# A change to a kernel

A Trainium2 kernel in raw Bass. Each change is traced through the code before it is run; then its result is given, and at the end why.

## The inputs

From the reference program:

~~~python
kernel_name = 'mk_vit_tower_cls_d1_tok_img768_r4_ca2e52'
~~~

The reference program's inputs, by name, type and shape:

~~~text
x: float32 [16, 3, 128, 128]
cls_tok: float32 [1, 1, 192]
L0_tok_pl_w: float32 [192, 3, 16, 16]
L0_tok_pl_b: float32 [192]
L0_tok_pl_dw: float32 [192, 1, 3, 3]
L0_tok_pl_pw: float32 [192, 192, 1, 1]
L0_tok_pl_pwb: float32 [192]
L0_tok_pg_w1: float32 [192, 768, 1, 1]
L0_tok_pg_b1: float32 [192]
L0_tok_pg_dw: float32 [192, 1, 3, 3]
L0_tok_pg_pw: float32 [192, 192, 1, 1]
L0_tok_pg_pwb: float32 [192]
L0_tok_pg_w2: float32 [192, 192, 1, 1]
L0_tok_pg_b2: float32 [192]
L0_tok_alpha: float32 [1, 192, 1, 1]
L0_tok_f1_dw: float32 [192, 1, 3, 3]
L0_tok_f1_pw: float32 [192, 192, 1, 1]
L0_tok_f1_pwb: float32 [192]
L0_tok_f2_dw: float32 [192, 1, 3, 3]
L0_tok_f2_pw: float32 [192, 192, 1, 1]
L0_tok_f2_pwb: float32 [192]
L0_tok_f3_dw: float32 [192, 1, 3, 3]
L0_tok_f3_pw: float32 [192, 192, 1, 1]
L0_tok_f3_pwb: float32 [192]
L0_tok_ln_g: float32 [192]
L0_tok_ln_b: float32 [192]
L0_tok_cls: float32 [1, 1, 192]
L0_attn_gamma: float32 [192]
L0_attn_beta: float32 [192]
L0_attn_w_qkv: float32 [2304, 192]
L0_attn_w_out: float32 [192, 768]
L0_attn_b_out: float32 [192]
L0_attn_sparsity: float32 []
L0_ffn_router_w: float32 [8, 192]
L0_ffn_Wg: float32 [8, 768, 192]
L0_ffn_Wu: float32 [8, 768, 192]
L0_ffn_Wd: float32 [8, 192, 768]
~~~

## The kernel

This version passes the check below. Parts that the changes do not touch are left out, as marked.

~~~python
from contextlib import ExitStack
import concourse.bass as bass
from concourse import mybir
F32 = mybir.dt.float32
F32R = mybir.dt.float32r
BF16 = mybir.dt.bfloat16
I32 = mybir.dt.int32
U32 = mybir.dt.uint32
ALU = mybir.AluOpType
ACT = mybir.ActivationFunctionType
AX = mybir.AxisListType
B, C, IMG, PATCH = 16, 3, 128, 16
G = IMG // PATCH
S = G * G
D = 192
HD = D // 2
NP_ = B * S
NT = NP_ + 2 * B
BH = B // 2
HALF = NP_ // 2
KC = C * PATCH * PATCH // 128
HEADS, DH = 12, 64
INNER = HEADS * DH
KEYS = S + 2
TT = 9
E, HID = 8, 4 * D
HC = HID // 128
EPS = 1e-5
ROWS = [128] * 8 + [NT - NP_]
FREE0, FREE1 = 16512, 229344
PL_B, PL_PWB, PG_B1, PG_PWB, PG_B2, ALPHA, F1_PWB, F2_PWB = range(8)
F3_PWB, LN_G, LN_B, GAMMA, BETA, B_OUT, CLS0, CLS1 = range(8)
DW_PL, DW_PG, DW_F1, DW_F2, DW_F3 = range(5)
PW_PL, PW_PG, PW_G2, PW_F1, PW_F2, PW_F3 = range(6)
BLOCKS = [(0, 3, 384), (3, 3, 384), (6, 3, NT - 768)]
def build_tower(nc, patches, plw, w1t, haar, ident_d, vecs_d, dws_d, pws_d, rows_d, sparsity, wqkv_d, wout_d,
                router_d, iota_d, wgu_d, wd_d, out):
    ctx = ExitStack()
    with ctx:
        o_scr = nc.dram_tensor("o_scratch", (NT, INNER), F32, kind="Internal").ap()
        plan = {}
        def place(zone, name, shape, dt):
            n = 1
            for k in shape[1:]:
                n *= k
            n *= 2 if dt == BF16 else 4
            at = (plan[zone] + 31) // 32 * 32
            plan[zone] = at + n
            assert plan[zone] <= FREE1, (name, plan[zone])
            return nc.alloc_sbuf_tensor_at(name, list(shape), dt, offset=at)
        def sem(name):
            return ctx.enter_context(nc.semaphore(name))
        def due(v):
            return not (isinstance(v, int) and v <= 0)
        plan["kept"] = FREE0
        ident = place("kept", "ident", [128, 128], F32)
        ones = place("kept", "ones", [128, 128], F32)
        rows = place("kept", "rows", [128, 6, D], F32)
        H = place("kept", "H", [128, TT, D], F32)
        vecs = place("kept", "vecs", [HD, 8, 2], F32)
        dws = place("kept", "dws", [HD, 2, 5, 9], F32)
        router = place("kept", "router", [128, 2, E], F32)
        iota = place("kept", "iota", [128, E], F32)
        gate = place("kept", "gate", [HD, 4, 2], F32)
        bn = place("kept", "bn", [128, TT, 6], F32)
        mv = place("kept", "mv", [128, TT, 2], F32)
        rstd = place("kept", "rstd", [128, 4, TT], F32)
        wsum = place("kept", "wsum", [128, 2, 96], F32)
        wabs = place("kept", "wabs", [128, 2], F32)
        wscale = place("kept", "wscale", [128, 8], F32)
        qrank = place("kept", "qrank", [128, 4], F32)
        thr = place("kept", "thr", [128, TT], I32)
        cand = place("kept", "cand", [128, TT], I32)
        biti = place("kept", "biti", [128, TT], I32)
        bitf = place("kept", "bitf", [128, TT], F32)
        hitb = place("kept", "hitb", [128, TT], I32)
        cnt = place("kept", "cnt", [128, TT], F32)
        junk = place("kept", "junk", [128, 2, INNER], BF16)
        logit = place("kept", "logit", [128, TT, E], F32)
        top8 = place("kept", "top8", [128, TT, 8], F32)
        idx8 = place("kept", "idx8", [128, TT, 8], U32)
        idxf = place("kept", "idxf", [128, TT, 2], F32)
        topw = place("kept", "topw", [128, 4, TT], F32)
        wsel = place("kept", "wsel", [128, 2, TT, E], F32)
        wE = place("kept", "wE", [128, TT, E], F32)
        Tqkv = place("kept", "Tqkv", [HD, 2, 3 * INNER], F32R)
        Tout = place("kept", "Tout", [128, HC, D], F32R)
        W0 = plan["kept"]
# ... lines 89 to 101 left out
        pws = place("tok", "pws", [HD, 6, 2, D], F32)
        wq_raw = place("tok", "wq_raw", [HD, 2, 3 * INNER], F32)
        wo_raw = place("tok", "wo_raw", [128, HC, D], F32)
        neg1 = place("tok", "neg1", [128, 3 * INNER], F32)
        plan["att"] = W0
        Z = place("att", "Z", [128, TT, D], F32)
        AB = place("att", "AB", [128, TT, D], F32)
        XH = place("att", "XH", [HD, 2, NT], F32R)
        XL = place("att", "XL", [HD, 2, NT], F32R)
        QKT = place("att", "QKT", [128, 12, NT], F32)
# ... lines 112 to 120 left out
        O = place("att", "O", [128, TT, INNER], F32)
        plan["out"] = W0
        OA = place("out", "OA", [128, TT, INNER], F32)
        OH = place("out", "OH", [128, HC, NT], F32R)
        OL = place("out", "OL", [128, HC, NT], F32R)
# ... lines 126 to 130 left out
        X6 = place("moe", "X6", [128, TT, 256], F32)
        XFh = place("moe", "XFh", [128, 2, NT], F32R)
        XFl = place("moe", "XFl", [128, 2, NT], F32R)
        raw_b = place("moe", "raw_b", [128, 2 * HID], F32)
        raw_d = place("moe", "raw_d", [128, HC, D], F32)
# ... lines 136 to 144 left out
        PS = ctx.enter_context(nc.psum_tensor("PS", [128, 8, 512], F32))
# ... lines 146 to 151 left out
        pads_zero, h8_zero = sem("pads_zero"), sem("h8_zero")
        fold_done, fold_copied = sem("fold_done"), sem("fold_copied")
        tanh_done, gate_done = sem("tanh_done"), sem("gate_done")
        job_done, job_copied = sem("job_done"), sem("job_copied")
        tap_done, mix_done = sem("tap_done"), sem("mix_done")
        wsum_ready, wmean_ready, wmean_read = sem("wsum_ready"), sem("wmean_ready"), sem("wmean_read")
        dve_done = sem("dve_done")
        var_ready, std_ready = sem("var_ready"), sem("std_ready")
        abs_in, abs_done = sem("abs_in"), sem("abs_done")
        sel1_step, sel2_step = sem("sel1_step"), sem("sel2_step")
        masked1, xT_done, xh_done, xl_done = (sem(n) for n in ("masked1", "xT_done", "xh_done", "xl_done"))
        qk_done, qk_copied_a, qk_copied_d = sem("qk_done"), sem("qk_copied_a"), sem("qk_copied_d")
        qkb_ready, xb_ready = sem("qkb_ready"), sem("xb_ready")
        scores_done, v_done, pT_done, pv_done = (sem(n) for n in ("scores_done", "v_done", "pT_done", "pv_done"))
        max_done, shifted, exp_done = sem("max_done"), sem("shifted"), sem("exp_done")
        pT_copied, v_copied, recip_done, o_ready = (sem(n) for n in ("pT_copied", "v_copied", "recip_done", "o_ready"))
        o_stored = [sem("o_stored0"), sem("o_stored1")]
        masked2, oT_done, oh_done, ol_done = (sem(n) for n in ("masked2", "oT_done", "oh_done", "ol_done"))
        proj_done, proj_added = sem("proj_done"), sem("proj_added")
# ... lines 171 to 178 left out
        JOBS = [("loc", 0), ("loc", 1), ("g", 0), ("g", 1), (PW_PL, 0), (PW_PL, 1), (PW_PG, 0), (PW_PG, 1),
                (PW_G2, 0), (PW_G2, 1), (PW_F1, 0), (PW_F1, 1), (PW_F2, 0), (PW_F2, 1), (PW_F3, 0), (PW_F3, 1)]
        DWS = [(DW_PL, 0), (DW_PL, 1), (DW_PG, 0), (DW_PG, 1), (DW_F1, 0), (DW_F1, 1), (DW_F2, 0), (DW_F2, 1),
# ... lines 182 to 185 left out
        def window(pad, m, h, dy, dx):
            return pad[:, m, h, dy:dy + G, dx:dx + G, :].rearrange("p y x b -> p y (x b)")
        def inside(pad, m, h):
            return window(pad, m, h, 1, 1)
        def cols(t, m, h):
            return t[:, m, h * HALF:(h + 1) * HALF].rearrange("p (y n) -> p y n", y=G)
        def slot(h):
            return h % 2 * (HEADS // 2) + h // 2
        def patch_rows(b):
            return bass.DynSlice(b + (b // BH) * (HALF - BH), S, step=BH)
        def batch_cols(t, b):
            return t[:, :, patch_rows(b)], t[:, :, NP_:NT].rearrange("p c (k b) -> p c k b", k=2)[:, :, :, bass.ts(b, 1)]
        def moe_columns(n):
            t0, nt, w = BLOCKS[n]
            return slice(t0 * 128, t0 * 128 + w)
        @block.sync
        def _(sp):
# ... lines 203 to 207 left out
            def store_o(b, r):
                sp.wait_ge(o_ready, b + 1)
                sp.dma_start(o_scr[patch_rows(b), :], o_b[r][0:S].rearrange("p h d -> p (h d)")).then_inc(o_stored[r], 16)
                sp.dma_start(o_scr[NP_:NT, :].rearrange("(k b) n -> k b n", k=2)[:, bass.ts(b, 1), :],
                             o_b[r][S:KEYS].rearrange("p h d -> p (h d)").unsqueeze(1)).then_inc(o_stored[r], 16)
            with sp.Fori(0, B // 2) as j:
                store_o(2 * j, 0)
# ... lines 215 to 217 left out
            for t in range(TT):
                sp.dma_start(O[0:ROWS[t], t, :], o_scr[t * 128:t * 128 + ROWS[t], :]).then_inc(l_o[t], 16)
            sp.wait_ge(xfl_done, TT)
            def load_expert(e):
                if due(3 * e):
                    sp.wait_ge(w_lo, 3 * e)
                sp.dma_start(raw_a[:], wgu_d[bass.ts(e, 1), 0:128, :].rearrange("e p n -> (e p) n")).then_inc(l_exp, 16)
                for half in range(2):
                    sp.dma_start(raw_b[64 * half:64 * half + 64, :],
                                 wgu_d[bass.ts(e, 1), 128:D, :].rearrange("e p n -> (e p) n")).then_inc(l_exp, 16)
                sp.dma_start(raw_d[:], wd_d[bass.ts(e, 1)].rearrange("e p c n -> (e p) c n")).then_inc(l_exp, 16)
# ... lines 229 to 240 left out
        def _(pool):
# ... lines 242 to 245 left out
            pool.dma_start(rows[:], rows_d[0:6, :].partition_broadcast(128)).then_inc(l_rows, 16)
            pool.dma_start(qrank[:, 0:1], sparsity.partition_broadcast(128)).then_inc(l_small, 16)
            pool.dma_start(iota[:], iota_d).then_inc(l_small, 16)
            pool.dma_start(router[:, 0, :], router_d[0:128, :]).then_inc(l_small, 16)
            pool.dma_start(router[0:64, 1, :], router_d[128:D, :]).then_inc(l_small, 16)
# ... lines 251 to 253 left out
            def x_copies(b, r):
                if due(b - 1):
                    pool.wait_ge(v_done, b - 1)
                for src, dst in ((XH, xh_b[r]), (XL, xl_b[r])):
                    a, c = batch_cols(src.bitcast(F32), b)
                    pool.tensor_copy(dst[:, :, 0:S], a)
                    last = pool.tensor_copy(dst[:, :, S:KEYS].unsqueeze(3), c)
                last.then_inc(xb_ready, 1)
# ... lines 262 to 268 left out
            def rests(e, r):
                pool.wait_ge(w_hi, 3 * (e + 1))
                if not (isinstance(e, int) and e < 2):
                    if due(TT * (e - 1)):
                        pool.wait_ge(down_done, TT * (e - 1))
                pool.tensor_tensor(Wl[r][:], raw_a[:], Wh[r].bitcast(F32)[:], ALU.subtract).then_inc(w_lo, 1)
                pool.wait_ge(w_lo, 3 * e + 1)
                pool.tensor_tensor(Wm[r][64:128, :], raw_b[64:128, :], Wm[r].bitcast(F32)[64:128, :],
                                   ALU.subtract).then_inc(w_lo, 1)
                pool.wait_ge(w_lo, 3 * e + 2)
                pool.tensor_tensor(Dl_[r][:], raw_d[:], Dh_[r].bitcast(F32)[:], ALU.subtract).then_inc(w_lo, 1)
            rests(0, 0)
            rests(1, 1)
# ... lines 282 to 285 left out
        def _(act):
# ... lines 287 to 299 left out
            for j, (kind, h) in enumerate(JOBS[:14]):
# ... lines 301 to 303 left out
                for m in range(2):
# ... lines 305 to 307 left out
                    bias = {"loc": PL_B, "g": PG_B1, PW_PL: PL_PWB, PW_PG: PG_PWB, PW_F1: F1_PWB, PW_F2: F2_PWB}.get(kind)
                    bias = gate[:, 3, m:m + 1] if bias is None else vecs[:, bias, m:m + 1]
                    if kind == "loc":
                        ins = act.activation(inside(padA, m, h), psv, ACT.Gelu, bias=bias)
# ... lines 312 to 322 left out
                        ins = act.activation(t1[:, m, c], ps, ACT.Relu, bias=bias)
                ins.then_inc(job_copied, 1)
            def sqrt(n):
                if due(n):
                    act.wait_ge(var_ready, n)
                act.activation(rstd[:, 1, :], rstd[:, 0, :], ACT.Sqrt).then_inc(std_ready, 1)
            for n in range(3):
                sqrt(n + 1)
            act.wait_ge(abs_in, 1)
            act.activation(AB[:], Z[:], ACT.Abs).then_inc(abs_done, 1)
            for n in range(6):
                g, c = n // 2, n % 2
                w = 512 if g < 2 else 32
                act.wait_ge(xT_done, n + 1)
                act.activation(XH[:, c, 512 * g:512 * g + w], PS[0:HD, 3 * c + g, 0:w], ACT.Copy).then_inc(xh_done, 1)
            for q in range(0, 36, 2):
                act.wait_ge(qk_done, q + 1)
                act.activation(QKT[:, q // 3, 352 * (q % 3):352 * (q % 3) + 352], PS[:, (6 + q) % 8, 0:352],
                               ACT.Copy).then_inc(qk_copied_a, 1)
            def copy_pT(b):
                act.wait_ge(pT_done, b + 1)
                if due(b):
                    act.wait_ge(pv_done, b)
                act.activation(pT_sb[:].rearrange("p (k h) n -> p k h n", k=2),
                               PS[0:KEYS, 4:6, 0:6 * KEYS].rearrange("p k (h n) -> p k h n", h=6),
                               ACT.Copy).then_inc(pT_copied, 1)
            def copy_v(b, r):
                act.wait_ge(v_done, b + 1)
                if due(b - 1):
                    act.wait_ge(pv_done, b - 1)
                act.activation(v_b[r][:, :, 0:DH].rearrange("p (k h) d -> p k h d", k=2),
                               PS[0:KEYS, 2:4, 0:384].rearrange("p k (h d) -> p k h d", h=6),
                               ACT.Copy).then_inc(v_copied, 1)
            def exp(b, r):
                act.wait_ge(shifted, b + 1)
                if due(b - 1):
                    act.wait_ge(pT_done, b - 1)
                act.activation(p_sb[r][:], s_sb[:], ACT.Exp, scale=wscale[0:KEYS, 4:5]).then_inc(exp_done, 1)
# ... lines 361 to 364 left out
            exp(1, 1)
            with act.Fori(1, B // 2) as j:
                for k in range(2):
                    copy_pT(2 * j + (k - 1))
                    copy_v(2 * j + k, k)
                    exp(2 * j + k, k)
            copy_pT(B - 1)
            for t in range(TT):
                act.wait_ge(l_o[t], 16)
                act.activation(OA[0:ROWS[t], t, :], O[0:ROWS[t], t, :], ACT.Abs).then_inc(abs_done, 1)
            for t in range(TT):
                act.wait_ge(oT_done, t + 1)
                act.activation(OH[:, :, t * 128:t * 128 + ROWS[t]].rearrange("p (k c) n -> p k c n", k=2),
                               PS[:, 2 * (t % 3):2 * (t % 3) + 2, 0:384].rearrange("p k (c n) -> p k c n", c=3)[:, :, :, 0:ROWS[t]],
                               ACT.Copy).then_inc(oh_done, 1)
            sqrt(4)
            for t in range(TT):
                act.wait_ge(xfT_done, t + 1)
                act.activation(XFh[:, :, t * 128:t * 128 + ROWS[t]],
                               PS[:, t % 4, 0:256].rearrange("p (c n) -> p c n", c=2)[:, :, 0:ROWS[t]],
                               ACT.Copy).then_inc(xfh_done, 1)
            act.wait_ge(diff_ready, 1)
            act.activation(topw[:, 1, :], topw[:, 0, :], ACT.Exp).then_inc(exp2_done, 1)
            def highs(e, r):
                act.wait_ge(l_exp, 64 * (e + 1))
                if not (isinstance(e, int) and e < 2):
                    if due(TT * (e - 1)):
                        act.wait_ge(down_done, TT * (e - 1))
                act.activation(Wh[r][:], raw_a[:], ACT.Copy).then_inc(w_hi, 1)
                act.activation(Wm[r][:], raw_b[:], ACT.Copy).then_inc(w_hi, 1)
                act.activation(Dh_[r][:], raw_d[:], ACT.Copy).then_inc(w_hi, 1)
# ... lines 396 to 430 left out
        def _(pe):
# ... lines 432 to 439 left out
            for j, (kind, h) in enumerate(JOBS):
# ... lines 441 to 473 left out
                        for k in range(2):
                            mm = pe.matmul(PS[0:HD, b0 + m, :], pws[:, kind, k, m * HD:m * HD + HD], src[:, k, c],
                                           start=(k == 0), stop=(k == 1))
                mm.then_inc(job_done, 1)
                if j == 0:
                    pe.wait_ge(wsum_ready, 2)
                    pe.wait_ge(fold_copied, 4)
                    pe.matmul(PS[:, 7, 0:1], ones[0:HD, :], wabs[0:HD, 0:1], start=True, stop=True)
                    pe.matmul(PS[:, 7, 1:2], ones[:, :], wabs[:, 1:2], start=True, stop=True).then_inc(wmean_ready, 1)
            pe.wait_ge(l_ident, 16)
            for g in range(3):
                for c in range(2):
                    for t in range(4 * g, min(4 * g + 4, TT)):
                        pe.wait_ge(masked1, t + 1)
                        tr = pe.transpose(PS[0:HD, 3 * c + g, (t % 4) * 128:(t % 4) * 128 + ROWS[t]],
                                          Z[0:ROWS[t], t, c * HD:c * HD + HD], ident[0:ROWS[t], 0:ROWS[t]])
                    tr.then_inc(xT_done, 1)
            pe.wait_ge(xh_done, 6)
            pe.wait_ge(xl_done, 6)
            for q in range(36):
# ... lines 494 to 496 left out
                for c in range(2):
                    for x in (XH, XL):
                        mm = pe.matmul(PS[:, (6 + q) % 8, 0:352], Tqkv[:, c, 128 * m:128 * m + 128],
                                       x[:, c, 352 * n:352 * n + 352], start=(c == 0 and x is XH), stop=(c == 1 and x is XL))
                mm.then_inc(qk_done, 1)
            def scores(b, r):
                pe.wait_ge(qkb_ready, b + 1)
                if due(b):
                    pe.wait_ge(shifted, b)
                for h in range(HEADS):
                    p = 64 * (h % 2)
                    mm = pe.matmul(PS[0:KEYS, h % 2, (h // 2) * KEYS:(h // 2 + 1) * KEYS],
                                   qk_b[r][p:p + 64, h // 2, :], qk_b[r][p:p + 64, 6 + h // 2, :],
                                   start=True, stop=True)
                mm.then_inc(scores_done, 1)
            def values(b, r):
                pe.wait_ge(xb_ready, b + 1)
                if due(b):
                    pe.wait_ge(v_copied, b)
                for k in range(2):
                    for c in range(2):
                        for x in (xh_b, xl_b):
                            mm = pe.matmul(PS[0:KEYS, 2 + k, 0:384], x[r][:, c, :],
                                           Tqkv[:, c, 2 * INNER + 384 * k:2 * INNER + 384 * k + 384],
                                           start=(c == 0 and x is xh_b), stop=(c == 1 and x is xl_b))
                mm.then_inc(v_done, 1)
            def transposed(b, r):
                pe.wait_ge(exp_done, b + 1)
                if due(b):
                    pe.wait_ge(pT_copied, b)
                for h in range(HEADS):
                    tr = pe.transpose(PS[0:KEYS, 4 + h // 6, (h % 6) * KEYS:(h % 6 + 1) * KEYS], p_sb[r][:, h, :],
                                      ident[0:KEYS, 0:KEYS])
                tr.then_inc(pT_done, 1)
            def weighted(b, r):
                pe.wait_ge(pT_copied, b + 1)
                pe.wait_ge(v_copied, b + 1)
                if due(b):
                    pe.wait_ge(o_ready, b)
                for h in range(HEADS):
                    mm = pe.matmul(PS[0:KEYS, 6 + h // 6, (h % 6) * (DH + 1):(h % 6 + 1) * (DH + 1)], pT_sb[:, slot(h), :],
                                   v_b[r][:, h, :], start=True, stop=True)
                mm.then_inc(pv_done, 1)
# ... lines 540 to 546 left out
            weighted(0, 0)
            with pe.Fori(1, B // 2) as j:
                for k in range(2):
                    scores(2 * j + k, k)
# ... lines 551 to 556 left out
            def turn_o(t):
                pe.wait_ge(masked2, t + 1)
                if due(t - 2):
                    pe.wait_ge(ol_done, t - 2)
                for c in range(HC):
                    tr = pe.transpose(PS[:, 2 * (t % 3) + c // 3, (c % 3) * 128:(c % 3) * 128 + ROWS[t]],
                                      O[0:ROWS[t], t, 128 * c:128 * c + 128], ident[0:ROWS[t], 0:ROWS[t]])
                tr.then_inc(oT_done, 1)
            def project(t):
                pe.wait_ge(oh_done, t + 1)
                pe.wait_ge(ol_done, t + 1)
                if due(t - 1):
                    pe.wait_ge(proj_added, t - 1)
                for c in range(HC):
                    for x in (OH, OL):
                        mm = pe.matmul(PS[0:ROWS[t], 6 + t % 2, 0:D], x[:, c, t * 128:t * 128 + ROWS[t]], Tout[:, c, :],
                                       start=(c == 0 and x is OH), stop=(c == HC - 1 and x is OL))
                mm.then_inc(proj_done, 1)
            turn_o(0)
            turn_o(1)
            for t in range(TT):
                if t + 2 < TT:
                    turn_o(t + 2)
                project(t)
            pe.wait_ge(x6_ready, 1)
            for t in range(TT):
                if due(t - 3):
                    pe.wait_ge(xfl_done, t - 3)
                for c in range(2):
                    tr = pe.transpose(PS[:, t % 4, 128 * c:128 * c + ROWS[t]], X6[0:ROWS[t], t, 128 * c:128 * c + 128],
                                      ident[0:ROWS[t], 0:ROWS[t]])
                tr.then_inc(xfT_done, 1)
            pe.wait_ge(xfl_done, TT)
            pe.wait_ge(xfh_done, TT)
            pe.wait_ge(l_small, 64)
            for t in range(TT):
                for c, p in ((0, 128), (1, 64)):
                    for x in (XFh, XFl):
                        mm = pe.matmul(PS[0:ROWS[t], 4, E * t:E * t + E],
                                       x.bitcast(F32)[0:p, c, t * 128:t * 128 + ROWS[t]], router[0:p, c, :],
                                       start=(c == 0 and x is XFh), stop=(c == 1 and x is XFl))
            mm.then_inc(logits_done, 1)
            def gate_up(e2, k):
# ... lines 600 to 618 left out
            def down(e2, k):
# ... lines 620 to 623 left out
                for i in range(3):
                    t = t0 + i
                    d = 3 * k + i
                    if not (isinstance(e2, int) and e2 == 0 and d < 2):
                        if due(18 * e2 + d - 1):
                            pe.wait_ge(down_added, 18 * e2 + d - 1)
                    cs = slice(128 * i, 128 * i + ROWS[t])
                    ps = PS[0:ROWS[t], 6 + d % 2, 0:D]
                    for m in range(HC):
                        pe.matmul(ps, hH[k % 2][:, m, cs], Dh_[r][:, m, :], start=(m == 0), stop=False)
# ... lines 634 to 636 left out
            def pe_pair(e2):
                gate_up(e2, 0)
                for k in range(1, 6):
                    gate_up(e2, k)
                    down(e2, k - 1)
                down(e2, 5)
            pe_pair(0)
            with pe.Fori(1, E // 2) as e2:
                pe_pair(e2)
        @block.vector
        def _(dve):
            count = [0]
            def link(ins):
                count[0] += 1
                ins.then_inc(dve_done, 1)
                dve.wait_ge(dve_done, count[0])
            link(dve.memset(ones[:], 1.0))
            link(dve.memset(wabs[:], 0.0))
            dve.wait_ge(l_wqkv, 16)
            link(dve.tensor_reduce(wsum[0:HD, 0, :], wq_raw[:].rearrange("p c (a n) -> p (c a) n", n=48), AX.X, ALU.add,
                                   apply_absolute_value=True))
            dve.tensor_reduce(wabs[0:HD, 0:1], wsum[0:HD, 0, :], AX.X, ALU.add).then_inc(wsum_ready, 1)
            dve.wait_ge(l_wout, 16)
            link(dve.tensor_reduce(wsum[:, 1, 0:24], wo_raw[:].rearrange("p c (a n) -> p (c a) n", n=48), AX.X, ALU.add,
                                   apply_absolute_value=True))
            dve.tensor_reduce(wabs[:, 1:2], wsum[:, 1, 0:24], AX.X, ALU.add).then_inc(wsum_ready, 1)
            dve.wait_ge(tanh_done, 1)
            dve.tensor_scalar(gate[:, 1, :], gate[:, 0, :], 1.0, 0.5, ALU.add, ALU.mult).then_inc(gate_done, 1)
            dve.wait_ge(gate_done, 1)
            dve.tensor_scalar(gate[:, 2, :], gate[:, 1, :], -1.0, 1.0, ALU.mult, ALU.add).then_inc(gate_done, 1)
            dve.tensor_tensor(gate[:, 3, :], gate[:, 1, :], vecs[:, PG_B2, :], ALU.mult).then_inc(gate_done, 1)
            dve.wait_ge(wmean_ready, 1)
            dve.tensor_scalar(wscale[:, 0:1], PS[:, 7, 0:1], 1.0 / (3 * INNER * D), None, ALU.mult).then_inc(wmean_read, 1)
            dve.tensor_scalar(wscale[:, 1:2], PS[:, 7, 1:2], 1.0 / (INNER * D), None, ALU.mult).then_inc(wmean_read, 1)
            dve.wait_ge(wmean_read, 2)
            link(dve.tensor_scalar(wscale[:, 2:4], wscale[:, 0:2], 1e-8, 0.5, ALU.add, ALU.mult))
            link(dve.scalar_tensor_tensor(wscale[:, 4:5], wscale[:, 0:1], wscale[:, 0:1], wscale[:, 0:1],
                                          ALU.mult, ALU.bypass))
            link(dve.tensor_scalar(wscale[:, 4:5], wscale[:, 4:5], float(DH) ** -0.5, None, ALU.mult))
            link(dve.tensor_tensor(wscale[:, 5:6], wscale[:, 0:1], wscale[:, 1:2], ALU.mult))
            link(dve.tensor_scalar(wscale[:, 6:8], wscale[:, 2:4], -1.0, None, ALU.mult))
            for c in range(2):
                link(dve.tensor_scalar(neg1[0:HD, :], wq_raw[:, c, :], wscale[0:HD, 6:7], None, ALU.is_lt))
                link(dve.scalar_tensor_tensor(Tqkv[:, c, :], wq_raw[:, c, :], wscale[0:HD, 2:3], neg1[0:HD, :],
                                              ALU.is_gt, ALU.subtract))
            flat = wo_raw[:].rearrange("p c n -> p (c n)")
            link(dve.tensor_scalar(neg1[:, 0:HC * D], flat, wscale[:, 7:8], None, ALU.is_lt))
            link(dve.scalar_tensor_tensor(Tout[:].rearrange("p c n -> p (c n)"), flat, wscale[:, 3:4],
                                          neg1[:, 0:HC * D], ALU.is_gt, ALU.subtract))
# ... lines 686 to 704 left out
            for h in range(2):
                dve.wait_ge(job_copied, 9 + h)
                for m in range(2):
                    c = slice(h * HALF, (h + 1) * HALF)
                    dve.scalar_tensor_tensor(inside(padA, m, h), cols(loc, m, h), gate[:, 2, m:m + 1], cols(t1, m, h),
                                             ALU.mult, ALU.add).then_inc(mix_done, 1)
                dve.wait_ge(mix_done, 2 * h + 2)
                dve.wait_ge(job_done, 5 + h)
# ... lines 713 to 717 left out
            for h in range(2):
                dve.wait_ge(job_copied, 13 + h)
                for m in range(2):
                    dve.tensor_tensor(inside(padA, m, h), cols(loc, m, h), cols(t1, m, h), ALU.add).then_inc(mix_done, 1)
                dve.wait_ge(mix_done, 6 + 2 * h)
                dve.wait_ge(job_done, 11 + h)
                depthwise(8 + h)
            dve.wait_ge(l_rows, 16)
            def row(n, k):
                return rows[:, n, :].unsqueeze(1).to_broadcast([128, k, D])
            for h in range(2):
                dve.wait_ge(job_done, 15 + h)
                for k in range(2):
                    t = 4 * h + 2 * k
                    link(dve.tensor_tensor(H[:, t:t + 2, :], PS[:, 2 * (2 + h) + k, 0:2 * D].rearrange("p (t d) -> p t d", t=2),
                                           row(F3_PWB, 2), ALU.add))
            n_ln = [0]
            def norm(src, dst, nt):
                for t in range(nt):
                    ins = dve.bn_stats(bn[:, t, :], src[:, t, 0:D])
                link(ins)
                for t in range(nt):
                    ins = dve.bn_aggr(mv[:, t, :], bn[:, t, :])
                link(ins)
                n_ln[0] += 1
                dve.tensor_scalar(rstd[:, 0, 0:nt], mv[:, 0:nt, 1], EPS, None, ALU.add).then_inc(var_ready, 1)
                dve.wait_ge(std_ready, n_ln[0])
                link(dve.reciprocal(rstd[:, 2, 0:nt], rstd[:, 1, 0:nt]))
                link(dve.tensor_tensor(rstd[:, 3, 0:nt], rstd[:, 2, 0:nt], rstd[:, 2, 0:nt], ALU.mult))
                link(dve.tensor_tensor(rstd[:, 3, 0:nt], rstd[:, 3, 0:nt], rstd[:, 0, 0:nt], ALU.mult))
                link(dve.tensor_scalar(rstd[:, 3, 0:nt], rstd[:, 3, 0:nt], -0.5, 1.5, ALU.mult, ALU.add))
                link(dve.tensor_tensor(rstd[:, 2, 0:nt], rstd[:, 2, 0:nt], rstd[:, 3, 0:nt], ALU.mult))
                for t in range(nt):
                    ins = dve.tensor_scalar(dst[:, t, 0:D], src[:, t, 0:D], mv[:, t, 0:1], rstd[:, 2, t:t + 1],
                                            ALU.subtract, ALU.mult)
                link(ins)
            link(dve.memset(rstd[:], 1.0))
            norm(H, H, 8)
            link(dve.tensor_tensor(H[:, 0:8, :], H[:, 0:8, :], row(LN_G, 8), ALU.mult))
            link(dve.tensor_tensor(H[:, 0:8, :], H[:, 0:8, :], row(LN_B, 8), ALU.add))
            dve.wait_ge(l_cls, 32)
            norm(H, Z, TT)
            norm(Z, Z, TT)
            link(dve.tensor_tensor(Z[:], Z[:], row(GAMMA, TT), ALU.mult))
            dve.tensor_tensor(Z[:], Z[:], row(BETA, TT), ALU.add).then_inc(abs_in, 1)
            dve.wait_ge(l_small, 64)
            for k, n in ((1, D), (2, INNER)):
                link(dve.tensor_scalar(qrank[:, k:k + 1], qrank[:, 0:1], float(n - 1), None, ALU.mult))
                link(dve.tensor_scalar(qrank[:, k:k + 1], qrank[:, k:k + 1], -1.0, float(n - 1), ALU.mult, ALU.add))
            def select(step, mag, n, k):
                link(dve.memset(thr[:], 0))
                link(dve.memset(bitf[:], float(1 << 30)))
                with dve.Fori(0, 31) as i:
                    base = 14 * i
                    dve.tensor_copy(biti[:], bitf[:]).then_inc(step, 1)
                    dve.wait_ge(step, base + 1)
                    dve.tensor_tensor(cand[:], thr[:], biti[:], ALU.bitwise_or).then_inc(step, 1)
                    dve.wait_ge(step, base + 2)
                    for t in range(TT):
                        if t >= 2:
                            dve.wait_ge(step, base + t + 1)
                        dve.tensor_scalar(junk[0:ROWS[t], t % 2, 0:n], mag[0:ROWS[t], t, :],
                                          cand.bitcast(F32)[0:ROWS[t], t:t + 1], None, ALU.is_ge, ALU.add,
                                          accum_out=cnt[0:ROWS[t], t:t + 1]).then_inc(step, 1)
                    dve.wait_ge(step, base + 11)
                    dve.scalar_tensor_tensor(hitb[:], cnt[:], qrank[:, k:k + 1], bitf[:], ALU.is_gt, ALU.mult).then_inc(step, 1)
                    dve.wait_ge(step, base + 12)
                    dve.tensor_tensor(thr[:], thr[:], hitb[:], ALU.bitwise_or).then_inc(step, 1)
                    dve.tensor_scalar(bitf[:], bitf[:], 0.5, None, ALU.mult).then_inc(step, 1)
                    dve.wait_ge(step, base + 14)
            link(dve.memset(cnt[:], 0.0))
            dve.wait_ge(abs_done, 1)
            select(sel1_step, AB, D, 1)
            for t in range(TT):
                dve.scalar_tensor_tensor(Z[:, t, :], AB[:, t, :], thr.bitcast(F32)[:, t:t + 1], Z[:, t, :],
                                         ALU.is_ge, ALU.mult).then_inc(masked1, 1)
            for n in range(6):
                g, c = n // 2, n % 2
                w = 512 if g < 2 else 32
                dve.wait_ge(xh_done, n + 1)
                dve.tensor_tensor(XL[:, c, 512 * g:512 * g + w], PS[0:HD, 3 * c + g, 0:w],
                                  XH.bitcast(F32)[:, c, 512 * g:512 * g + w], ALU.subtract).then_inc(xl_done, 1)
            link(dve.tensor_tensor(H[:], H[:], row(B_OUT, TT), ALU.add))
            for r in range(2):
                link(dve.memset(v_b[r][:, :, DH:DH + 1], 1.0))
# ... lines 803 to 808 left out
            def qk_copies(b, r):
                if due(b - 1):
                    dve.wait_ge(scores_done, b - 1)
                a, c = batch_cols(QKT, b)
                dve.tensor_copy(qk_b[r][:, :, 0:S], a)
                dve.tensor_copy(qk_b[r][:, :, S:KEYS].unsqueeze(3), c).then_inc(qkb_ready, 1)
            def shift(b):
                dve.wait_ge(scores_done, b + 1)
                sc = PS[0:KEYS, 0:2, 0:6 * KEYS].rearrange("p k (h n) -> p k h n", h=6)
                m = mx[:, 0, :].rearrange("p (k h) -> p k h", k=2)
                dve.tensor_reduce(m, sc, AX.X, ALU.max).then_inc(max_done, 1)
                dve.wait_ge(max_done, b + 1)
                if due(b):
                    dve.wait_ge(exp_done, b)
                dve.tensor_tensor(s_sb[:].rearrange("p (k h) n -> p k h n", k=2), sc,
                                  m.unsqueeze(3).to_broadcast([KEYS, 2, 6, KEYS]), ALU.subtract).then_inc(shifted, 1)
            def normalize(b, r):
                dve.wait_ge(pv_done, b + 1)
                pv = PS[0:KEYS, 6:8, 0:6 * (DH + 1)].rearrange("p k (h d) -> p k h d", h=6)
                rc = mx[:, 1, :].rearrange("p (k h) -> p k h", k=2)
                dve.reciprocal(rc.unsqueeze(3), pv[:, :, :, DH:DH + 1]).then_inc(recip_done, 1)
                dve.wait_ge(recip_done, b + 1)
                if not (isinstance(b, int) and b < 2):
                    if due(16 * b - 16 * r):
                        dve.wait_ge(o_stored[r], 16 * b - 16 * r)
                dve.tensor_tensor(o_b[r][:].rearrange("p (k h) d -> p k h d", k=2), pv[:, :, :, 0:DH],
                                  rc.unsqueeze(3).to_broadcast([KEYS, 2, 6, DH]), ALU.mult).then_inc(o_ready, 1)
            qk_copies(0, 0)
            qk_copies(1, 1)
# ... lines 838 to 840 left out
            normalize(0, 0)
            with dve.Fori(1, B // 2 - 1) as j:
                for k in range(2):
                    qk_copies(2 * j + k + 1, 1 - k)
                    shift(2 * j + k)
                    normalize(2 * j + (k - 1), 1 - k)
            qk_copies(B - 1, 1)
            shift(B - 2)
            normalize(B - 3, 1)
            shift(B - 1)
            normalize(B - 2, 0)
            normalize(B - 1, 1)
            dve.wait_ge(abs_done, 1 + TT)
            select(sel2_step, OA, INNER, 2)
            for t in range(TT):
                p = ROWS[t]
                dve.scalar_tensor_tensor(O[0:p, t, :], OA[0:p, t, :], thr.bitcast(F32)[0:p, t:t + 1], O[0:p, t, :],
                                         ALU.is_ge, ALU.mult).then_inc(masked2, 1)
            def rest_o(t):
                dve.wait_ge(oh_done, t + 1)
                cs = slice(t * 128, t * 128 + ROWS[t])
                dve.tensor_tensor(OL[:, :, cs].rearrange("p (k c) n -> p k c n", k=2),
                                  PS[:, 2 * (t % 3):2 * (t % 3) + 2, 0:384].rearrange("p k (c n) -> p k c n", c=3)[:, :, :, 0:ROWS[t]],
                                  OH.bitcast(F32)[:, :, cs].rearrange("p (k c) n -> p k c n", k=2),
                                  ALU.subtract).then_inc(ol_done, 1)
            def add_projection(t):
                p = ROWS[t]
                dve.wait_ge(proj_done, t + 1)
                dve.scalar_tensor_tensor(H[0:p, t, :], PS[0:p, 6 + t % 2, 0:D], wscale[0:p, 5:6], H[0:p, t, :],
                                         ALU.mult, ALU.add).then_inc(proj_added, 1)
            rest_o(0)
            for t in range(TT):
# ... lines 873 to 878 left out
            for t in range(TT):
                dve.wait_ge(xfh_done, t + 1)
                cs = slice(t * 128, t * 128 + ROWS[t])
                dve.tensor_tensor(XFl[:, :, cs], PS[:, t % 4, 0:256].rearrange("p (c n) -> p c n", c=2)[:, :, 0:ROWS[t]],
                                  XFh.bitcast(F32)[:, :, cs], ALU.subtract).then_inc(xfl_done, 1)
            link(dve.memset(logit[:, 8, :], 0.0))
            dve.wait_ge(logits_done, 1)
# ... lines 886 to 892 left out
            link(ins)
            dve.tensor_tensor(topw[:, 0, :], top8[:, :, 1], top8[:, :, 0], ALU.subtract).then_inc(diff_ready, 1)
            link(dve.tensor_copy(idxf[:], idx8[:, :, 0:2]))
            dve.wait_ge(exp2_done, 1)
# ... lines 897 to 905 left out
            def hidden(e2, k):
                w = BLOCKS[k % 3][2]
                for m in range(HC + 1):
# ... lines 909 to 916 left out
                    if m > 0:
                        i = 6 * k + m - 1
                        dve.wait_ge(hh_done, 36 * e2 + i + 1)
                        dve.tensor_tensor(hL[k % 2][:, m - 1, 0:w], hp[(m - 1) % 2][:, 0:w],
                                          hH[k % 2].bitcast(F32)[:, m - 1, 0:w], ALU.subtract).then_inc(hl_done, 1)
            def add_down(e2, k):
                n = k % 3
                for i in range(3):
# ... lines 925 to 933 left out
                    dve.scalar_tensor_tensor(H[0:p, t, :], PS[0:p, 6 + d % 2, 0:D], w, H[0:p, t, :], ALU.mult,
                                             ALU.add).then_inc(down_added, 1)
            def dve_pair(e2):
                hidden(e2, 0)
                for k in range(1, 6):
                    hidden(e2, k)
                    add_down(e2, k - 1)
                add_down(e2, 5)
# ... lines 942 to 944 left out
def haar_matrix(np):
    one = np.array([[1.0, 1.0], [1.0, -1.0]])
    k = np.arange(256)
    m = np.ones((256, 256))
    for level in range(4):
        band = k >> 2 * (3 - level) & 3
        y, x = k // 16 >> level & 1, k % 16 >> level & 1
        m *= one[band >> 1][:, x] * one[band & 1][:, y]
    return m / 16
def kernel(**inputs):
# ... lines 955 to 967 left out
    arrays = {
# ... lines 969 to 982 left out
        "iota": c(np.tile(np.arange(E, dtype=np.float32), (128, 1))),
# ... lines 984 to 987 left out
    args = [nc.dram_tensor(k, v.shape, mybir.dt.from_np(v.dtype), kind="ExternalInput").ap() for k, v in arrays.items()]
    args.append(nc.dram_tensor("out", (B, KEYS, D), F32, kind="ExternalOutput").ap())
# ... lines 990 to 993 left out
~~~

## The check

Each version is built for the chip and then run in the instruction-level simulator with its race detector on. The run must end, and the outputs must be finite and agree with the reference within bounds. A version can fail by a data race, a semaphore race, a deadlock, NaN or inf, wrong values, a read of memory that it has not written, or a refusal by the build. The simulator fills memory that was never written with NaN and refuses most reads of bytes that still belong to an earlier tile.

## Change 1, to the kernel above

~~~diff
--- before.py
+++ after.py
@@ -26,6 +26,7 @@
 E, HID = 8, 4 * D
 HC = HID // 128
 EPS = 1e-5
+PASSES = 5
 ROWS = [128] * 8 + [NT - NP_]
 FREE0, FREE1 = 16512, 229344
 PL_B, PL_PWB, PG_B1, PG_PWB, PG_B2, ALPHA, F1_PWB, F2_PWB = range(8)
@@ -60,6 +61,7 @@
         vecs = place("kept", "vecs", [HD, 8, 2], F32)
         dws = place("kept", "dws", [HD, 2, 5, 9], F32)
         router = place("kept", "router", [128, 2, E], F32)
+        below = place("kept", "below", [128, 2, INNER], F32)
         iota = place("kept", "iota", [128, E], F32)
         gate = place("kept", "gate", [HD, 4, 2], F32)
         bn = place("kept", "bn", [128, TT, 6], F32)
@@ -68,13 +70,21 @@
         wsum = place("kept", "wsum", [128, 2, 96], F32)
         wabs = place("kept", "wabs", [128, 2], F32)
         wscale = place("kept", "wscale", [128, 8], F32)
-        qrank = place("kept", "qrank", [128, 4], F32)
+        qrank = place("kept", "qrank", [128, 5], F32)
         thr = place("kept", "thr", [128, TT], I32)
         cand = place("kept", "cand", [128, TT], I32)
         biti = place("kept", "biti", [128, TT], I32)
         bitf = place("kept", "bitf", [128, TT], F32)
         hitb = place("kept", "hitb", [128, TT], I32)
         cnt = place("kept", "cnt", [128, TT], F32)
+        asum = place("kept", "asum", [128, TT], F32)
+        lev = place("kept", "lev", [128, TT], F32)
+        inv = place("kept", "inv", [128, TT], F32)
+        err = place("kept", "err", [128, TT], F32)
+        work = place("kept", "work", [128, 4, TT], F32)
+        far = place("kept", "far", [128, 1], F32)
+        far_i = place("kept", "far_i", [128, 1], I32)
+        pick = place("kept", "pick", [128, TT, 8], F32)
         junk = place("kept", "junk", [128, 2, INNER], BF16)
         logit = place("kept", "logit", [128, TT, E], F32)
         top8 = place("kept", "top8", [128, TT, 8], F32)
@@ -158,7 +168,9 @@
         dve_done = sem("dve_done")
         var_ready, std_ready = sem("var_ready"), sem("std_ready")
         abs_in, abs_done = sem("abs_in"), sem("abs_done")
-        sel1_step, sel2_step = sem("sel1_step"), sem("sel2_step")
+        asum_set, far_ready, far_summed, below_done = (sem(n) for n in ("asum_set", "far_ready", "far_summed", "below_done"))
+        count_done = [[sem(f"count_done{w}{p}") for p in range(PASSES)] for w in range(2)]
+        bit_step = [sem("bit_step0"), sem("bit_step1")]
         masked1, xT_done, xh_done, xl_done = (sem(n) for n in ("masked1", "xT_done", "xh_done", "xl_done"))
         qk_done, qk_copied_a, qk_copied_d = sem("qk_done"), sem("qk_copied_a"), sem("qk_copied_d")
         qkb_ready, xb_ready = sem("qkb_ready"), sem("xb_ready")
@@ -329,7 +341,10 @@
             for n in range(3):
                 sqrt(n + 1)
             act.wait_ge(abs_in, 1)
-            act.activation(AB[:], Z[:], ACT.Abs).then_inc(abs_done, 1)
+            act.wait_ge(asum_set, 1)
+            for t in range(TT):
+                act.activation(AB[0:ROWS[t], t, :], Z[0:ROWS[t], t, :], ACT.Abs,
+                               accum_out=asum[0:ROWS[t], t:t + 1]).then_inc(abs_done, 1)
             for n in range(6):
                 g, c = n // 2, n % 2
                 w = 512 if g < 2 else 32
@@ -371,7 +386,8 @@
             copy_pT(B - 1)
             for t in range(TT):
                 act.wait_ge(l_o[t], 16)
-                act.activation(OA[0:ROWS[t], t, :], O[0:ROWS[t], t, :], ACT.Abs).then_inc(abs_done, 1)
+                act.activation(OA[0:ROWS[t], t, :], O[0:ROWS[t], t, :], ACT.Abs,
+                               accum_out=asum[0:ROWS[t], t:t + 1]).then_inc(abs_done, 1)
             for t in range(TT):
                 act.wait_ge(oT_done, t + 1)
                 act.activation(OH[:, :, t * 128:t * 128 + ROWS[t]].rearrange("p (k c) n -> p k c n", k=2),
@@ -480,6 +496,10 @@
                     pe.wait_ge(fold_copied, 4)
                     pe.matmul(PS[:, 7, 0:1], ones[0:HD, :], wabs[0:HD, 0:1], start=True, stop=True)
                     pe.matmul(PS[:, 7, 1:2], ones[:, :], wabs[:, 1:2], start=True, stop=True).then_inc(wmean_ready, 1)
+            def sum_far(which):
+                pe.wait_ge(far_ready, which + 1)
+                pe.matmul(PS[:, 0, 0:1], ones[:], far[:], start=True, stop=True).then_inc(far_summed, 1)
+            sum_far(0)
             pe.wait_ge(l_ident, 16)
             for g in range(3):
                 for c in range(2):
@@ -572,6 +592,7 @@
                         mm = pe.matmul(PS[0:ROWS[t], 6 + t % 2, 0:D], x[:, c, t * 128:t * 128 + ROWS[t]], Tout[:, c, :],
                                        start=(c == 0 and x is OH), stop=(c == HC - 1 and x is OL))
                 mm.then_inc(proj_done, 1)
+            sum_far(1)
             turn_o(0)
             turn_o(1)
             for t in range(TT):
@@ -651,6 +672,7 @@
                 ins.then_inc(dve_done, 1)
                 dve.wait_ge(dve_done, count[0])
             link(dve.memset(ones[:], 1.0))
+            dve.memset(asum[:], 1.0).then_inc(asum_set, 1)
             link(dve.memset(wabs[:], 0.0))
             dve.wait_ge(l_wqkv, 16)
             link(dve.tensor_reduce(wsum[0:HD, 0, :], wq_raw[:].rearrange("p c (a n) -> p (c a) n", n=48), AX.X, ALU.add,
@@ -752,6 +774,8 @@
                                             ALU.subtract, ALU.mult)
                 link(ins)
             link(dve.memset(rstd[:], 1.0))
+            link(dve.memset(cnt[:], 0.0))
+            link(dve.memset(top8[:], 0.0))
             norm(H, H, 8)
             link(dve.tensor_tensor(H[:, 0:8, :], H[:, 0:8, :], row(LN_G, 8), ALU.mult))
             link(dve.tensor_tensor(H[:, 0:8, :], H[:, 0:8, :], row(LN_B, 8), ALU.add))
@@ -764,30 +788,76 @@
             for k, n in ((1, D), (2, INNER)):
                 link(dve.tensor_scalar(qrank[:, k:k + 1], qrank[:, 0:1], float(n - 1), None, ALU.mult))
                 link(dve.tensor_scalar(qrank[:, k:k + 1], qrank[:, k:k + 1], -1.0, float(n - 1), ALU.mult, ALU.add))
-            def select(step, mag, n, k):
-                link(dve.memset(thr[:], 0))
-                link(dve.memset(bitf[:], float(1 << 30)))
+                link(dve.tensor_scalar(qrank[:, 2 + k:3 + k], qrank[:, k:k + 1], 4.0, None, ALU.subtract))
+            def count_all(step, base, mag, n, level):
+                for t in range(TT):
+                    if t >= 2:
+                        dve.wait_ge(step, base + t - 1)
+                    dve.tensor_scalar(junk[0:ROWS[t], t % 2, 0:n], mag[0:ROWS[t], t, :], level[0:ROWS[t], t:t + 1],
+                                      None, ALU.is_ge, ALU.add, accum_out=cnt[0:ROWS[t], t:t + 1]).then_inc(step, 1)
+                dve.wait_ge(step, base + TT)
+            def select_by_bits(step, mag, n, k):
+                dve.memset(thr[:], 0).then_inc(step, 1)
+                dve.memset(bitf[:], float(1 << 30)).then_inc(step, 1)
+                dve.wait_ge(step, 2)
                 with dve.Fori(0, 31) as i:
-                    base = 14 * i
+                    base = 14 * i + 2
                     dve.tensor_copy(biti[:], bitf[:]).then_inc(step, 1)
                     dve.wait_ge(step, base + 1)
                     dve.tensor_tensor(cand[:], thr[:], biti[:], ALU.bitwise_or).then_inc(step, 1)
                     dve.wait_ge(step, base + 2)
-                    for t in range(TT):
-                        if t >= 2:
-                            dve.wait_ge(step, base + t + 1)
-                        dve.tensor_scalar(junk[0:ROWS[t], t % 2, 0:n], mag[0:ROWS[t], t, :],
-                                          cand.bitcast(F32)[0:ROWS[t], t:t + 1], None, ALU.is_ge, ALU.add,
-                                          accum_out=cnt[0:ROWS[t], t:t + 1]).then_inc(step, 1)
-                    dve.wait_ge(step, base + 11)
+                    count_all(step, base + 2, mag, n, cand.bitcast(F32))
                     dve.scalar_tensor_tensor(hitb[:], cnt[:], qrank[:, k:k + 1], bitf[:], ALU.is_gt, ALU.mult).then_inc(step, 1)
                     dve.wait_ge(step, base + 12)
                     dve.tensor_tensor(thr[:], thr[:], hitb[:], ALU.bitwise_or).then_inc(step, 1)
                     dve.tensor_scalar(bitf[:], bitf[:], 0.5, None, ALU.mult).then_inc(step, 1)
                     dve.wait_ge(step, base + 14)
-            link(dve.memset(cnt[:], 0.0))
-            dve.wait_ge(abs_done, 1)
-            select(sel1_step, AB, D, 1)
+            def select(which, mag, n, k, start, slope):
+                link(dve.tensor_scalar(lev[:], asum[:], qrank[:, 0:1], start / n, ALU.mult, ALU.mult))
+                link(dve.tensor_scalar(inv[:], asum[:], 1.0 / (n * n * slope), None, ALU.mult))
+                for p in range(PASSES):
+                    if p:
+                        link(dve.tensor_tensor(work[:, 1], err[:], inv[:], ALU.mult))
+                        link(dve.tensor_tensor(work[:, 1], work[:, 1], work[:, 0], ALU.mult))
+                        link(dve.tensor_tensor(lev[:], lev[:], work[:, 1], ALU.add))
+                    step = count_done[which][p]
+                    count_all(step, 0, mag, n, lev)
+                    if p:
+                        link(dve.tensor_copy(work[:, 2], err[:]))
+                    link(dve.tensor_scalar(err[:], cnt[:], qrank[:, 2 + k:3 + k], None, ALU.subtract))
+                    link(dve.tensor_tensor(work[:, 3], err[:], err[:], ALU.mult))
+                    link(dve.tensor_scalar(work[:, 0], work[:, 3], 16.0, None, ALU.is_ge))
+                    if p and p < PASSES - 1:
+                        link(dve.tensor_tensor(work[:, 2], work[:, 2], err[:], ALU.subtract))
+                        link(dve.tensor_tensor(work[:, 1], work[:, 1], work[:, 2], ALU.mult))
+                        link(dve.scalar_tensor_tensor(work[:, 1], inv[:], 30.0, work[:, 1], ALU.mult, ALU.add))
+                        link(dve.tensor_tensor(work[:, 2], work[:, 2], work[:, 2], ALU.mult))
+                        link(dve.tensor_scalar(work[:, 2], work[:, 2], 30.0, None, ALU.add))
+                        link(dve.reciprocal(work[:, 2], work[:, 2]))
+                        link(dve.tensor_tensor(inv[:], work[:, 1], work[:, 2], ALU.mult))
+                link(dve.memset(work[32:64, 0, 8:9], 0.0))
+                link(dve.memset(work[64:128, 0, 8:9], 0.0))
+                dve.tensor_reduce(far[:, 0:1], work[:, 0], AX.X, ALU.add).then_inc(far_ready, 1)
+                for t in range(TT):
+                    p = ROWS[t]
+                    dve.scalar_tensor_tensor(below[0:p, t % 2, 0:n], mag[0:p, t, :], lev[0:p, t:t + 1], mag[0:p, t, :],
+                                             ALU.is_lt, ALU.mult).then_inc(below_done, 1)
+                    dve.wait_ge(below_done, 2 * TT * which + 2 * t + 1)
+                    dve.max(top8[0:p, t, :], below[0:p, t % 2, 0:n]).then_inc(below_done, 1)
+                    dve.wait_ge(below_done, 2 * TT * which + 2 * t + 2)
+                link(dve.tensor_scalar(work[:, 1], cnt[:], qrank[:, k:k + 1], -1.0, ALU.subtract, ALU.mult))
+                link(dve.tensor_tensor(pick[:], iota[:].unsqueeze(1).to_broadcast([128, TT, 8]),
+                                       work[:, 1].unsqueeze(2).to_broadcast([128, TT, 8]), ALU.is_gt))
+                link(dve.scalar_tensor_tensor(pick[:].rearrange("p t e -> p (t e)"), pick[:].rearrange("p t e -> p (t e)"),
+                                              3e38, top8[:].rearrange("p t e -> p (t e)"), ALU.mult, ALU.add))
+                link(dve.tensor_reduce(thr.bitcast(F32)[:], pick[:], AX.X, ALU.min))
+                dve.wait_ge(far_summed, which + 1)
+                link(dve.tensor_copy(far_i[0:1, :], PS[0:1, 0, 0:1]))
+                left = dve.value_load(far_i[0:1, 0:1], min_val=0, max_val=NT)
+                with dve.If(left > 0):
+                    select_by_bits(bit_step[which], mag, n, k)
+            dve.wait_ge(abs_done, TT)
+            select(0, AB, D, 1, 1.43, 0.566)
             for t in range(TT):
                 dve.scalar_tensor_tensor(Z[:, t, :], AB[:, t, :], thr.bitcast(F32)[:, t:t + 1], Z[:, t, :],
                                          ALU.is_ge, ALU.mult).then_inc(masked1, 1)
@@ -850,8 +920,8 @@
             shift(B - 1)
             normalize(B - 2, 0)
             normalize(B - 1, 1)
-            dve.wait_ge(abs_done, 1 + TT)
-            select(sel2_step, OA, INNER, 2)
+            dve.wait_ge(abs_done, 2 * TT)
+            select(1, OA, INNER, 2, 1.74, 0.489)
             for t in range(TT):
                 p = ROWS[t]
                 dve.scalar_tensor_tensor(O[0:p, t, :], OA[0:p, t, :], thr.bitcast(F32)[0:p, t:t + 1], O[0:p, t, :],
~~~

### Trace

1. Hunks in order.
- `PASSES = 5`.
- New `below` [128,2,768] F32 in zone "kept", between `router` and `iota`.
- `qrank` widened to 5 columns; new `asum`, `lev`, `inv`, `err`, `work`, `far`, `far_i`, `pick`.
- `sel1_step`, `sel2_step` replaced by `asum_set`, `far_ready`, `far_summed`, `below_done`, ten `count_done`, two `bit_step`.
- ScalarE: the Abs of `Z` split into 9 tiles of `ROWS[t]` rows with `accum_out=asum`; `abs_done` reaches 9.
- The Abs of `O` also gets `accum_out=asum`; `abs_done` reaches 18.
- TensorE: `sum_far(0)` writes `PS[:, 0, 0:1]` before the `Z` transposes; `sum_far(1)` before `turn_o(0)`.
- VectorE: memsets of `asum`, `cnt`, `top8`; `qrank[:, 3:5]`; `count_all`, `select_by_bits`, the new `select`; `abs_done` waits become 9 and 18.

2. Space. "kept" grows by 6144 (`below`) plus about 700 bytes of small tensors and alignment, and `W0` moves with it. Several placements of "tok", "att" and "moe" are left out, so the total against `FREE1` cannot be formed. The printed part of "att" is 6912·2 + 8448·2 + 50688 + 27648, about 109 KB. The assertion in `place` remains an open risk.

3. Who writes `AB` before its first read? `ROWS[8] = 1056 - 1024 = 32`. The old line `act.activation(AB[:], Z[:], ACT.Abs)` wrote all 128 partitions of all 9 tiles. The new loop writes `AB[0:ROWS[t], t, :]`, so tile 8 gets rows 0..31 only. Rows 32..127 of `AB[:, 8, :]` have no printed writer under that name.

4. Readers of `AB`. `count_all` reads `mag[0:ROWS[t], t, :]`, and the `below` step reads `mag[0:p, t, :]`; both stay inside the written rows. The mask loop after `select(0, ...)` is unchanged:
`dve.scalar_tensor_tensor(Z[:, t, :], AB[:, t, :], thr.bitcast(F32)[:, t:t + 1], Z[:, t, :], ALU.is_ge, ALU.mult)`.
For t = 0..7 it reads written rows. For t = 8 it reads all 128 partitions, 96 of them no longer written by ScalarE. The second mask loop uses `OA[0:p, t, :]` and has no such read, which shows the first loop relied on the full-height Abs.

5. What do those bytes hold? `plan["att"] = W0`, so `Z` sits at W0..W0+6912 and `AB` at W0+6912..W0+13824. Tile 8 of `AB` is offset 6912 + 8·768 = 13056 to 13824. The zone "tok" is set up in lines 89 to 101, which are left out; its printed tensors `pws`, `wq_raw`, `wo_raw`, `neg1` are used before "att". The bytes are therefore either still another tensor's data or never written. No printed line writes them as `AB`. Parts of `act_block` are left out, but the diff adds no memset of `AB`, and the passing code had no need of one. The result goes to `Z[32:128, 8, :]`, which the transposes do not read (`Z[0:ROWS[t], t, ...]`), and `is_ge` yields 0 or 1, so no NaN travels on. The fault is the read itself, certain on every schedule.

6. Is anything met earlier? First-read check of the new names in `select(0)`.
- `asum`: `memset(asum[:], 1.0)`, ordered to ScalarE by `act.wait_ge(asum_set, 1)`; VectorE reads after `abs_done >= 9`. Whether `accum_out` overwrites the 1.0 or adds to it, it only moves the starting level.
- `lev`, `inv`: written whole first.
- p = 0: `err`, `work[:, 3]`, `work[:, 0]` written whole. p = 1: `work[:, 1]` written from `err` and `inv`, `work[:, 2]` copied from `err`. Each is written before its read.
- `cnt` and `top8`: memset whole, which covers rows 32..127 of tile 8.
- `qrank[:, 3]`, `qrank[:, 4]`: k = 1, 2 give columns 3 and 4 of 5.
- `far` is written for 128 rows; `far_i[0:1]` is written before `value_load`.
- The divisor is a square plus 30, so the reciprocal is finite.

7. `count_all` waits, base 0. t = 2 waits for 1 (tile 0 done, `junk` slot 0 free), t = 5 waits for 4, t = 8 waits for 7, and the end waits for 9. Each pass owns its semaphore. In the bit loop, i = 0 has base 2: copy gives 3, the or gives 4, counts give 5..13, `hitb` 14 = base + 12, the last two 16 = base + 14, which is the base of i = 1. At i = 30 base is 422 and the end 436. The numbers agree. The two memsets are waited together at 2.

8. `below_done`. which = 0: t = 0 waits 1 and 2, t = 8 waits 17 and 18. which = 1 starts at 19. Every increment is waited at once. `tensor_reduce(far, work[:, 0])` is not linked, but only reads `work[:, 0]`, whose memsets are linked; the next write of `work[:, 0]` is in `select(1)`, after `far_summed >= 1`, which follows `far_ready`.

9. PSUM bank 0, first use. `sum_far(0)` waits `far_ready >= 1`, issued by VectorE far behind `abs_in`. ScalarE's Abs, which VectorE waited on, stands after its job copies on a strict FIFO queue, and VectorE's reads for `H` are linked and use banks 4..7. VectorE copies `PS[0:1, 0, 0:1]` after `far_summed`, linked, before any `masked1`; the transposes into bank 0 wait on `masked1`. Ordered.

10. Second use. `sum_far(1)` waits `far_ready >= 2`; the last bank-0 reader `shift(B - 1)` precedes `shifted`, the exp, `pT_done`, `pv_done` and `normalize`. `turn_o(0)` waits `masked2`, after the linked copy. No cycle: `far_ready` does not depend on any TensorE work placed after `sum_far`.

11. `asum` rewritten by the second Abs: it waits on `l_o[t]`, which follows the stores gated by `o_ready`, long after the linked reads of `select(0)`. `top8` is reused by the router later on VectorE behind links.

12. Legality. The memsets start at partitions 32 and 64 with 32 and 64 rows. `dve.max` writes 8 values per row. `far_i` is a 4-byte SBUF target from a PSUM source. `link` uses a build-time count and is not called inside the `If`; `select_by_bits` uses its own `bit_step`. On `value_load` and `If` in the builder the Trainium skill does not say, so a refusal there cannot be shown. In `pick`, 3e38 plus a small value stays finite; rows where every entry is masked give a threshold of 3e38 only with the fallback taken.

13. Weighing. A refusal for space or for the new control flow is possible but not shown. Synchronisation closes in steps 7 to 11. The read of `AB[32:128, 8, :]` in the first mask loop, at t = 8, is certain and has no writer under that name after the change. The forecast is a failure by a read of unwritten or foreign bytes; a pass would need the simulator to let that read through, since the value reaches no output.

Verdict before the run: it reads memory that it has not written, or goes out of bounds (chance of passing: 17 in 100).

### Result

The version read memory that it had not written, or went out of bounds.

~~~text
RuntimeError: Attempt to read data for sbuf tensor AB_107 (id: 64) accessed memory that's potentially conflicting with
  - patch_90 (line 51, 
~~~

## Trying a fix

Step 5 found this fault. The tensor `AB_107` is `AB`, read by the first mask loop at t = 8 in partitions 32 to 127, and `patch_90` is presumably the conflicting earlier tensor there; the message is cut. The loop needs the `ROWS[t]` bound that the second mask loop has.

~~~diff
--- before.py
+++ after.py
@@ -860,5 +860,6 @@
             select(0, AB, D, 1, 1.43, 0.566)
             for t in range(TT):
-                dve.scalar_tensor_tensor(Z[:, t, :], AB[:, t, :], thr.bitcast(F32)[:, t:t + 1], Z[:, t, :],
+                p = ROWS[t]
+                dve.scalar_tensor_tensor(Z[0:p, t, :], AB[0:p, t, :], thr.bitcast(F32)[0:p, t:t + 1], Z[0:p, t, :],
                                          ALU.is_ge, ALU.mult).then_inc(masked1, 1)
             for n in range(6):
~~~

Every printed read of `AB` then stays in the rows that the Abs writes. The printed transposes read only `Z[0:ROWS[t], t, ...]`, so leaving the other rows of `Z` unmasked changes no output, and `masked1` still counts to 9. No space or semaphore is added. The remaining risk is a fault that the first one hid: the second selection with its larger rows, the branch on `left`, or the second use of PSUM bank 0. Chance of passing: 87 in 100.

The patched version passed the check.

The run confirms that bounding the first mask loop by `ROWS[t]` is enough for the check, and that no second fault stood behind it on the path simulated; the patched version was not run on a chip. It does not show whether `select_by_bits` was entered. The patch cures the fault by removing the read. It gives up only the unused mask values in `Z[32:128, 8, :]`, with no added wait. A full-height Abs on tile 8 would be another place to mend.

## Why change 1 failed

The deciding rule comes from the check: the simulator refuses most reads, under a new name, of bytes that still belong to an earlier tensor. Before the change, `act.activation(AB[:], Z[:], ACT.Abs)` wrote all 128 partitions of `AB`, and that protected the full-height mask line. By the printed code only the checker objects: the stale bytes decide a 0 or 1 mask on `Z[32:128, 8, :]`, and the transposes read `Z[0:ROWS[t], t, ...]` only (not run on a chip).

The trace in hindsight. Steps 3 and 4 decided it, and both hold. Step 5 left open whether the bytes were foreign or never written, because the zone's lines are left out; the message points to an earlier tensor that was not among those the step listed. Step 2 (space) and step 12 (`value_load`, `If`) stayed open on unprinted lines and builder behaviour; the build accepted both, as the simulator ran. Step 9 rested in part on left-out lines for the banks of the job copies. Step 6 is wrong in one detail: `asum` moves not only the starting level `lev` but also the step size `inv`, which is computed from it; this has no part in the fault. The trace named no second fault, and the patched version, which keeps every line of steps 6 to 12, passed.

To carry over. When a change narrows a writer from a whole tensor to `0:ROWS[t]` rows per tile, list every reader of that tensor, unchanged lines included, and compare its partition range with the new writer's on the short last tile.
